# Transformer layer: causal attention with ALiBi rows, then routed top-two experts

A Trainium2 kernel in raw Bass, and a series of changes to it. Each change is traced through the code, then its result is given.

The kernel runs as four phases, one instruction stream per engine in each, ordered only by semaphores. `project` walks the tokens in 8 chunks of 512: it normalises them, projects q, k and v, splits q and k into three bf16 parts and stores these in DRAM, and in the later chunks the PE and the vector engine already work on early row-maxima items. `attend` runs 16 steps, one per batch element and group of four heads; `load_rows` stacks six partial products in `qs` and `ks`, `products` and `max_item` find the row maxima in `mpsum`, and `split_maxima`, `turned` and `maxima_rows` bring the negated maxima into rows 102 to 104 of `qs` before `scores` reads them. `experts` gathers routed rows through 71 tiles of gate, up and down products, and `combine` projects the attention output and adds the expert rows. `m_ready` and `m_taken` (preset to 2) count the maxima items in `ITEM_NO` order.

## The inputs

The reference program's inputs, by name, type and shape:

~~~text
L0_attn_x: float32 [4, 1024, 256]
L0_attn_Wq: float32 [256, 256]
L0_attn_Wk: float32 [256, 256]
L0_attn_Wv: float32 [256, 256]
L0_attn_Wo: float32 [256, 256]
L0_attn_bo: float32 [256]
L0_ffn_router_logits: float32 [256, 8]
L0_ffn_gating_einsum: float32 [8, 2, 256, 256]
L0_ffn_linear: float32 [8, 256, 256]
L0_ffn_per_expert_scale: float32 [8]
L0_ffn_router_scale: float32 [256]
~~~

## The kernel

This version passes the check below. Parts that the changes do not touch are left out, as marked.

~~~python
from contextlib import ExitStack
import concourse.bass as bass
from concourse import mybir
import math
import numpy as np
P = 128
F32 = mybir.dt.float32
BF16 = mybir.dt.bfloat16
I32 = mybir.dt.int32
U32 = mybir.dt.uint32
U16 = mybir.dt.uint16
ALU = mybir.AluOpType
ACT = mybir.ActivationFunctionType
AX_X = mybir.AxisListType.X
ds = bass.ds
B, S, D = 4, 1024, 256
NH, HD = 16, 16
TOK = B * S
NT = TOK // P
DH = D // P
NQ = NH // 4
NE, HID = 8, 256
CH = 512
NC = TOK // CH
XR = 4
NST = (2 * TOK + NE * (P - 1)) // P
LN_EPS, RMS_EPS = 1e-5, 1e-6
NEG = -1e30
KT = S // P
Q_PART = [0, 1, 2, 0, 1, 0]
K_PART = [0, 0, 0, 1, 1, 2]
R_ALIBI = 6 * HD
R_MAX = R_ALIBI + 6
ROWS = R_MAX + 3
VW = HD + 1
SCALE = float(HD) ** -0.5
UNITS = [
# ... lines 38 to 47 left out
NU = len(UNITS)
LOW_LAST, HIGH_FIRST = (2, 0), (2, 1)
DIAG = [[c for c, kt, q0, _ in u if q0 == kt * P] for u in UNITS]
MASKED = [sum(map(len, DIAG[:u])) for u in range(NU + 1)]
def pv_pieces(u):
    unit = UNITS[u]
    if u == LOW_LAST[0]:
        return ([unit[0]], 1), ([unit[1]], 2)
    diagonal = [(c, kt, q0, P) for c, kt, q0, _ in unit if q0 == kt * P]
    if diagonal:
        return ([(c + P, kt, q0 + P, w - P) for c, kt, q0, w in unit if w > P], 0), (diagonal, len(diagonal))
    (c, kt, q0, w), = unit
    return ([(c, kt, q0, w // 2)], 0), ([(c + w // 2, kt, q0 + w // 2, w // 2)], 0)
PV = [pv_pieces(u) for u in range(NU)]
PRING = 3
SRING = 3
RR = 8
AHEAD = 6
FIRST_ROWS = (B * NQ - 1, 5)
PAIRS = 2 * NU
PV_AT = [[] for _ in range(PAIRS)]
# ... lines 69 to 71 left out
PV_LAST = [[], []] + PV_AT[:-3] + [PV_AT[-3] + PV_AT[-2] + PV_AT[-1]]
ITEMS = []
# ... lines 74 to 77 left out
NI = len(ITEMS) + 1
LEAD = 8
def pair_items():
    first = NI - 1 - LEAD
    out = [[(1, LEAD + p)] for p in range(first)] + [[(2, k)] for k in range(LEAD)]
    out[first + 2].insert(0, (1, NI - 1))
    return out
PAIR_ITEMS = pair_items()
assert len(PAIR_ITEMS) == PAIRS and sum(map(len, PAIR_ITEMS)) == NI
COUNTS = "counts"
COUNT_AT = (1, 10)
SOFTMAX_AT = (1, 5)
MAP_FROM = 5
MAP_UNITS = (6, 7, 8, 9)
def item_orders():
    seq = [(0, k) for k in range(NI - 1)] + [(1, 0), (1, 1), (0, NI - 1)] + [(1, k) for k in range(2, LEAD)]
    for t in range(B * NQ):
        for p, pair in enumerate(PAIR_ITEMS):
            seq += [COUNTS] * ((t, p) == COUNT_AT) + [(t + j, k) for j, k in pair if t + j < B * NQ]
    return {item: n for n, item in enumerate(item for item in seq if item[1] != NI - 1)}
ITEM_NO = item_orders()
EARLY = {(3, 3 + k): (0, k) for k in range(3)}
EARLY |= {(4 + k // 5, 1 + k % 5): (0, 3 + k) for k in range(15)}
EARLY |= {(7, 1 + k): (1, k) for k in range(LEAD)}
N_EARLY = NI - 1 + LEAD
ROWS_AT = {(2, q): (0, (2 * q, 2 * q + 1)) for q in range(3)} | {(4 + k, 1): (1, (2 * k, 2 * k + 1)) for k in range(3)}
assert [ITEM_NO[item] for _, item in sorted(EARLY.items())] == list(range(N_EARLY))
def max_slot(n):
    return 0 if n < N_EARLY else (n - N_EARLY + 1) % 2
def score_slots():
    p, = [p for p, pair in enumerate(PAIR_ITEMS) if (1, NI - 1) in pair]
    seq = [("T", 0)] + [("S", 0, h) for h in range(4)]
    for n in range(1, B * NQ * NU):
        t, j = (n - 1) // NU, (n - 1) % NU + 1
        for h in range(4):
            seq.append(("S", n, h))
            if p // 2 + 1 == j and 2 * (p % 2) == h and t + 1 < B * NQ:
                seq.append(("T", t + 1))
    return seq, {user: i for i, user in enumerate(seq)}
SCORE_SEQ, SCORE_AT = score_slots()
def score_buffers():
    spread = SCORE_AT["S", NU * (B * NQ - 1) + 1, 0]
    buffer, was, last = {}, {}, {}
    for i, user in enumerate(SCORE_SEQ):
        k = i - spread
        if i == 0:
            buffer[user], was[user] = SRING + 2, None
            continue
        buffer[user] = i % SRING if k < 0 else SRING + k % 7 if k % 7 < 4 else (spread + k % 7 - 4) % SRING
        was[user] = last.get(buffer[user])
        last[buffer[user]] = user
    return buffer, was
SCORE_BUF, SCORE_WAS = score_buffers()
T_UNIT, T_HEAD = next((n, h) for (_, n, h), after in zip(SCORE_SEQ[1:], SCORE_SEQ[2:]) if after == ("T", 1))
def head_buffers(nc, ctx, stacks):
    sem = lambda name: ctx.enter_context(nc.semaphore(name))
    return {
        "qs": [stacks[0:ROWS, i, 0] for i in range(NQ)],
        "ks": [stacks[0:ROWS, i, 1] for i in range(NQ)],
        "stack_in": [sem(f"stack_in{i}") for i in range(NQ)],
        "const_in": sem("const_in"),
    }
STACK_DMAS = 2 * len(Q_PART)
def load_rows(sp, scratch, heads, b, hq, products):
    parts_of = scratch["qk"][hq]
    for r in products:
        for side, dst, part in ((0, heads["qs"][hq], Q_PART[r]), (1, heads["ks"][hq], K_PART[r])):
            src = parts_of[part, 4 * HD * side:4 * HD * (side + 1), S * b:S * (b + 1)]
            sp.dma_start(dst[HD * r:HD * (r + 1), :, :], src.rearrange("(h d) t -> d h t", d=HD)).then_inc(heads["stack_in"][hq], 16)
def load_quad(sp, scratch, heads, b, hq):
    load_rows(sp, scratch, heads, b, hq, range(len(Q_PART)))
class Room:
    def __init__(self, buffer):
        self.words, self.at = buffer, 0
    def __call__(self, shape, dt=F32):
        n = math.prod(shape[1:]) // (2 if dt is BF16 else 1)
        part = self.words[0:shape[0], self.at:self.at + n]
        self.at += n
        if dt is not F32:
            part = part.bitcast(dt)
        dims = "abcde"[:len(shape) - 1]
        return part.rearrange(f"p ({' '.join(dims)}) -> p {' '.join(dims)}", **dict(zip(dims, shape[1:])))
def project(nc, ctx, ins, scratch, keep, heads, ahead):
    sem = lambda name: ctx.enter_context(nc.semaphore(name))
# ... lines 162 to 207 left out
    RING = 2
    def chunks(eng, body):
        for c in range(NC):
            body(c, c % 2, c + 1 < NC, c // 2)
    x_rows = ins["x"].rearrange("(c t p) d -> c p t d", c=NC, p=P)
    xn_rows = scratch["xn"].rearrange("(c t p) d -> c p t d", c=NC, p=P)
    def on_sync(sp):
        for i in range(2):
# ... lines 216 to 223 left out
        sp.dma_start(w_qk[:, :, :, :], ins["w_qk"]).then_inc(weights_in, 16)
        for i in range(1, XR):
            sp.dma_start(x_in[:, i], x_rows[i]).then_inc(x_loaded[i], 16)
        def stores(c, par, load):
            sp.wait_ge(xn_ready, c + 1)
            sp.dma_start(xn_rows[ds(c, 1)].rearrange("a p t d -> (a p) t d"), xn[:, par]).then_inc(x_stored[par], 16)
            if load:
                sp.dma_start(x_in[:, c % XR], x_rows[c + XR]).then_inc(x_loaded[c % XR], 16)
            for q in range(NQ):
                sp.wait_ge(p3_ready, 4 * c + q + 1 + RING)
                sp.dma_start(scratch["qk"][q].rearrange("a p t -> p a t")[:, :, ds(CH * c, CH)],
                             parts[:, q]).then_inc(parts_stored[q], 16)
                if (c, q) == (NC - 1, 2):
                    ahead["maxima_rows"](sp, 0, 0)
                if (c, q) == (2, 0):
                    for j in range(NQ):
                        sp.wait_ge(parts_stored[j], 16 + 16 * 2)
                if (c, q) in ROWS_AT:
                    load_rows(sp, scratch, heads, 0, *ROWS_AT[c, q])
        sp.wait_ge(unused_set, 2)
        sp.dma_start(scratch["map"].rearrange("(p s) c -> p (s c)", p=P), unused[:, :, :].rearrange("p s c -> p (s c)")).then_inc(map_stored, 16)
        sp.dma_start(keep["escale"][:, :], ins["expert_scale"].partition_broadcast(P)).then_inc(map_stored, 16)
        for q in range(NQ):
            sp.dma_start(heads["qs"][q][R_ALIBI:R_MAX, :, :], ins["c_q"][q]).then_inc(heads["const_in"], 16)
            sp.dma_start(heads["ks"][q][R_ALIBI:ROWS, :, :], ins["c_k"]).then_inc(heads["const_in"], 16)
        for c in range(NC):
            stores(c, c % 2, c + XR < NC)
    def on_gpsimd(pool):
        pool.sem_inc(p3_ready, RING)
        pool.memset(ident[:, :], 0.0).then_inc(pool_step, 1)
        pool.memset(mhalf[:, :], -0.5).then_inc(const_set, 1)
# ... lines 255 to 257 left out
        for v in vals:
            pool.memset(v.rearrange("p t q h w -> p (t q h) w")[:, :, HD:VW], 1.0).then_inc(ones_set, 1)
        pool.wait_ge(const_set, 2)
        STEPS = 5
        def rstds(c, par):
            k = 1 + STEPS * c
            pool.wait_ge(mv_ready, c + 1)
            pool.sem_inc(passed, 1)
            pool.tensor_scalar(veps[:, par], mv[:, par, :, 1], LN_EPS, None, ALU.add).then_inc(pool_step, 1)
            pool.wait_ge(pool_step, k + 1)
            pool.tensor_tensor(rstd[:, par], veps[:, par], mhalf[:, 0:4], ALU.pow).then_inc(rstd_ready, 1)
            pool.wait_ge(rstd_ready, c + 1)
            pool.tensor_tensor(rsq[:, par], rstd[:, par], rstd[:, par], ALU.mult).then_inc(pool_step, 1)
            pool.wait_ge(pool_step, k + 2)
            pool.tensor_tensor(msq[:, par], rsq[:, par], mv[:, par, :, 1], ALU.mult).then_inc(pool_step, 1)
            pool.wait_ge(pool_step, k + 3)
            pool.tensor_scalar(msqe[:, par], msq[:, par], RMS_EPS, None, ALU.add).then_inc(pool_step, 1)
            pool.wait_ge(pool_step, k + 4)
            pool.tensor_tensor(rms[:, par], msqe[:, par], mhalf[:, 0:4], ALU.pow).then_inc(pool_step, 1)
            pool.wait_ge(pool_step, k + 5)
            if c >= 2:
                pool.wait_ge(v_taken, 4 * (c - 1) + RING)
            pool.tensor_scalar(rscaled[:, par], rms[:, par], float(D) ** -0.5, None, ALU.mult).then_inc(rms_ready, 1)
        pool.iota(unused[:, :, 0], pattern=[[0, NST]], base=0, channel_multiplier=1).then_inc(unused_set, 1)
        pool.iota(unused[:, :, 1], pattern=[[1, NST]], base=2 * TOK, channel_multiplier=NST).then_inc(unused_set, 1)
        for c in range(2):
            rstds(c, c)
        def body(c, par, nxt, i):
            if not nxt:
                ahead["split_maxima"](pool, 0)
            for q in range(NQ):
                pool.wait_ge(p2_ready, 4 * c + q + 1)
                pool.tensor_tensor(parts[:, q, 2], rest[:, q % 2], parts[:, q, 1], ALU.subtract).then_inc(p3_ready, 1)
            if c + 2 < NC:
                rstds(c + 2, par)
        mask = keep["mask"]
        pool.memset(mask[:, :], 0.0).then_inc(mask_set, 1)
        pool.wait_ge(mask_set, 1)
        pool.affine_select(out=mask[:, :], in_=mask[:, :], compare_op=ALU.is_ge, fill=NEG,
                           base=S - P, pattern=[[-1, S]], channel_multiplier=1).then_inc(mask_set, 1)
        early = keep["route"]
        pool.iota(early["rank_of"], pattern=[[-1, NE]], base=NE, channel_multiplier=0, allow_small_or_imprecise_dtypes=True).then_inc(mask_set, 1)
        pool.iota(early["tile_no"], pattern=[[1, NST], [0, NE]], base=0, channel_multiplier=0, allow_small_or_imprecise_dtypes=True).then_inc(mask_set, 1)
        pool.memset(early["reset"], 1.0).then_inc(mask_set, 1)
        pool.memset(early["ones"], 1.0).then_inc(mask_set, 1)
        pool.wait_ge(mask_set, 6)
        pool.memset(early["reset"][:, :, 0:1], 0.0).then_inc(mask_set, 1)
        pool.affine_select(out=early["tri"], in_=early["ones"], compare_op=ALU.is_gt, fill=0.0,
                           base=0, pattern=[[1, P]], channel_multiplier=-1).then_inc(mask_set, 1)
        for k in range(2):
# ... lines 308 to 311 left out
    def on_vector(dve):
        dve.sem_inc(rest_ready, RING)
        dve.sem_inc(ahead["m_taken"], ahead["RING"])
        def scale_router():
            dve.wait_ge(weights_in, 64)
            for dh in range(DH):
                last = dve.tensor_scalar(w_vr[:, dh, D:D + NE], w_vr[:, dh, D:D + NE], rscale[:, dh:dh + 1], None, ALU.mult)
            last.then_inc(rweight_set, 1)
        def early(c, place):
            if (c, place) in EARLY:
                t, k = EARLY[c, place]
                if ITEM_NO[t, k] == 0:
                    dve.wait_ge(mask_set, 12)
                ahead["max_item"](dve, t, t, k)
        def statistics(c, par):
            if c >= 2:
                dve.wait_ge(rms_ready, c - 1)
            dve.wait_ge(x_loaded[c % XR], 16 * (c // XR + 1))
            for t in range(4):
                last = dve.bn_stats(stats[:, par, t], x_in[:, c % XR, t])
            last.then_inc(dve_step, 1)
            dve.wait_ge(dve_step, c + 1)
            dve.sem_inc(passed, 1)
            for t in range(4):
                last = dve.bn_aggr(mv[:, par, t], stats[:, par, t])
            last.then_inc(mv_ready, 1)
# ... lines 338 to 346 left out
        normalise(0, 0, 0)
        scale_router()
        statistics(1, 1)
        def body(c, par, nxt, i):
            if nxt:
                normalise(c + 1, 1 - par, i + par)
            for q in range(NQ):
                n = 4 * c + q
                early(c, 1 + q)
                dve.wait_ge(p1_ready, n + 1)
                dve.wait_ge(p3_ready, n + 1)
                dve.tensor_tensor(rest[:, q % 2], qkpsum[:, q % 2], parts[:, q, 0], ALU.subtract).then_inc(rest_ready, 1)
            for place in range(5, 9):
                early(c, place)
            if c + 2 < NC:
                statistics(c + 2, par)
        chunks(dve, body)
    def on_scalar(act):
        act.sem_inc(v_taken, RING)
        def evacuate(c, par, dh):
            act.wait_ge(tp_ready, 2 * c + 1 + dh)
            act.activation(xT[:, par, dh], tpsum[:, dh], ACT.Copy).then_inc((xT0_ready, xT1_ready)[dh], 1)
        def first_part(c, q):
            act.wait_ge(qk_ready, 4 * c + q + 1)
            act.wait_ge(parts_stored[q], 16 * (c + 1))
            act.activation(parts[:, q, 0], qkpsum[:, q % 2], ACT.Copy).then_inc(p1_ready, 1)
        def second_part(c, q):
            act.wait_ge(rest_ready, 4 * c + q + 1 + RING)
            act.activation(parts[:, q, 1], rest[:, q % 2], ACT.Copy).then_inc(p2_ready, 1)
        for dh in range(DH):
            evacuate(0, 0, dh)
        act.wait_ge(ones_set, B)
        def body(c, par, nxt, i):
            first_part(c, 0)
            for q in range(1, NQ):
                first_part(c, q)
                second_part(c, q - 1)
            if not nxt:
                ahead["turned"](act, 0)
            if nxt:
                evacuate(c + 1, 1 - par, 0)
            second_part(c, NQ - 1)
            if nxt:
                evacuate(c + 1, 1 - par, 1)
            act.wait_ge(rms_ready, c + 1)
            for t in range(4):
                act.wait_ge(v_ready, 4 * c + t + 1)
                act.activation(vals[c // 2][:, 4 * par + t].rearrange("p q h w -> p (q h) w")[:, :, 0:HD],
                               vpsum[t % 2][:, 0:D].rearrange("p (g w) -> p g w", w=HD), ACT.Copy)
                act.activation(keep["logits"][:, 4 * c + t, :],
                               vpsum[t % 2][:, D:D + NE], ACT.Copy, scale=rscaled[:, par, t:t + 1]).then_inc(v_taken, 1)
        chunks(act, body)
    def on_tensor(pe):
        pe.wait_ge(const_set, 2)
        def transposes(c, par):
            pe.wait_ge(xn_ready, c + 1)
            for dh in range(DH):
                for t in range(4):
                    last = pe.transpose(tpsum[:, dh, t * P:(t + 1) * P], xn[:, par, t, dh * P:(dh + 1) * P], ident[:, :])
                last.then_inc(tp_ready, 1)
        transposes(0, 0)
        pe.wait_ge(weights_in, 64)
        pe.wait_ge(rweight_set, 1)
        def early(c, place):
            if (c, place) in EARLY:
                t, k = EARLY[c, place]
                if ITEM_NO[t, k] == 0:
                    pe.wait_ge(heads["const_in"], 16 * 2 * NQ)
                ahead["products"](pe, t, 0, t, k)
        def body(c, par, nxt, i):
            early(c, 0)
            pe.wait_ge(xT0_ready, c + 1)
            pe.wait_ge(xT1_ready, c + 1)
            for q in range(NQ):
                pe.wait_ge(rest_ready, 4 * c + q + 1)
                for dh in range(DH):
                    last = pe.matmul(qkpsum[:, q % 2], w_qk[:, dh, q], xT[:, par, dh], start=dh == 0, stop=dh == DH - 1)
                last.then_inc(qk_ready, 1)
                early(c, 1 + q)
                if (c, q) == (NC - 1, 2):
                    ahead["products"](pe, 0, 0, 0, NI - 1)
            if nxt:
                transposes(c + 1, 1 - par)
                early(c, 5)
            for t in range(4):
                pe.wait_ge(v_taken, 4 * c + t + 1)
                for dh in range(DH):
                    last = pe.matmul(vpsum[t % 2][:, 0:D + NE], xT[:, par, dh, t * P:(t + 1) * P], w_vr[:, dh],
                                     start=dh == 0, stop=dh == DH - 1)
                last.then_inc(v_ready, 1)
                if not nxt:
                    early(c, 5 + t)
        chunks(pe, body)
    stored = {"x": x_stored, "parts": parts_stored, "map": map_stored, "p3": p3_ready, "vt": v_taken, "rest": rest_ready, "iotas": mask_set}
    return {"sync": on_sync, "gpsimd": on_gpsimd, "scalar": on_scalar, "vector": on_vector, "tensor": on_tensor}, stored
def gather_rows(pool, scratch, keep, s):
    pool.indirect_dma_start(keep["rows"][:, s % RR], None, scratch["xn"],
                            bass.IndirectOffsetOnAxis(ap=keep["places"][:, s, 0:1].bitcast(U32), axis=0)).then_inc(keep["rows_in"][s % RR], 16)
def attend(nc, ctx, ins, scratch, keep, heads, stored):
    sb = lambda name, shape, dt=F32: ctx.enter_context(nc.sbuf_tensor(name, shape, dt))
    sem = lambda name: ctx.enter_context(nc.semaphore(name))
    qs, ks, vals, probs = heads["qs"], heads["ks"], keep["vals"], keep["probs"]
    junk = sb("junk", [P, 2, S], BF16)
    maxima = sb("maxima", [P, 2, 4, KT])
    mrest = sb("mrest", [P, 4 * KT])
    msplit = sb("msplit", [P, 3, 4 * KT], BF16)
    mparts = sb("mparts", [12 * KT, 2, P], BF16)
    ident_b = sb("ident_b", [P, P], BF16)
    room, early = keep["w_gu_room"], keep["route"]
    rank_of, tile_no, reset, ones, tri = (early[name] for name in ("rank_of", "tile_no", "reset", "ones", "tri"))
    logit, escale = keep["logits"][:, :, :], keep["escale"]
    hit, key, masked_l, expd, prob, picked = (room([P, NT, NE]) for _ in range(6))
# ... lines 459 to 469 left out
    mpsum, spsum, cpsum = keep["mpsum"], keep["spsum"], keep["cpsum"]
    stack_in = heads["stack_in"]
    mrow_in = [sem(f"mrow_in{i}") for i in range(NQ)]
    cleared = sem("cleared")
    passed = sem("passed3")
    m_ready = sem("m_ready")
    m_taken = sem("m_taken")
    t_ready = sem("t_ready")
    t_taken = sem("t_taken")
    max_step = sem("max_step")
    max_split = sem("max_split")
# ... lines 481 to 493 left out
    RING = 2
    def wait_apart(eng, sem, value):
        eng.wait_ge(sem, value)
        eng.sem_inc(passed, 1)
    def score_bank(user):
        i = SCORE_BUF[user]
        return spsum[:, i] if i < SRING else mpsum[:, (i - SRING) // 2, CH * ((i - SRING) % 2):CH * ((i - SRING) % 2 + 1)]
    def steps(eng, body):
        for t in range(B * NQ):
            body(t, t // NQ, t % NQ, lambda j, t=t: t + j < B * NQ)
    def quad(b, hq, j):
        return b + (hq + j) // NQ, (hq + j) % NQ
    def maxima_rows(sp, n, hq):
        sp.wait_ge(t_taken, n + 1)
        sp.dma_start(qs[hq][R_MAX:ROWS, :, :], mparts[:, hq % 2, :]).then_inc(mrow_in[hq], 16)
    def split_maxima(pool, t):
        top = maxima[:, t % 2].rearrange("p h q -> p (h q)")
        wait_apart(pool, m_taken, ITEM_NO[t, NI - 2] + 1 + RING)
        if t == 0:
            pool.tensor_scalar(ident_b[:, :], keep["ident"][:, :], 1.0, None, ALU.mult).then_inc(ident_set, 1)
        else:
            pool.wait_ge(t_ready, t)
        pool.tensor_scalar(msplit[:, 0], top, -1.0, None, ALU.mult).then_inc(max_step, 1)
# ... lines 517 to 523 left out
        pool.tensor_scalar(msplit[:, 2], mrest[:, :], -1.0, None, ALU.mult).then_inc(max_split, 1)
    def max_item(dve, t, hq, k):
        n = ITEM_NO[t, k]
        slot = max_slot(n)
        dve.wait_ge(m_taken, n + 1)
        if k == 0 and t >= 2:
            dve.wait_ge(max_split, t - 1)
        wait_apart(dve, m_ready, n + 1)
        for h, qt, c in ITEMS[k]:
            w = (qt + 1) * P
            last = dve.tensor_tensor_reduce(junk[:, n % RING, c:c + w], mpsum[:, slot, c:c + w], keep["mask"][:, S - w:S], 1.0, 3 * NEG,
                                            ALU.add, ALU.max, maxima[:, hq % 2, h, qt:qt + 1])
        last.then_inc(m_taken, 1)
    def turned(act, t):
        act.wait_ge(t_ready, t + 1)
        act.activation(mparts[:, t % 2, :], score_bank(("T", t))[0:12 * KT, 0:P], ACT.Copy).then_inc(t_taken, 1)
    def score_buffer(pe, *user):
        was = SCORE_WAS[user]
        if user == ("T", 0):
            pe.wait_ge(ident_set, 1)
        elif was is None and SCORE_BUF[user] >= SRING:
            pe.wait_ge(m_taken, max(ITEM_NO.values()) + 1 + RING)
        elif was and was[0] == "T":
            pe.wait_ge(t_taken, was[1] + 1)
        elif was:
            pe.wait_ge(exp_done, 4 * was[1] + was[2] + 1 + SRING)
    def products(pe, t, b, hq, k):
        if k == NI - 1:
            score_buffer(pe, "T", t)
            pe.wait_ge(max_split, t + 1)
            pe.matmul(score_bank(("T", t))[0:12 * KT, 0:P], msplit[:, :, :].rearrange("p j m -> p (j m)"), ident_b[:, :],
                      start=True, stop=True).then_inc(t_ready, 1)
            return
        n = ITEM_NO[t, k]
        slot = max_slot(n)
        if k == 0:
            pe.wait_ge(stack_in[hq], 16 * STACK_DMAS * (b + 1))
        pe.wait_ge(m_taken, n + 2 if n < N_EARLY else n + 1)
        for h, qt, at in ITEMS[k]:
            w = (qt + 1) * P
            for c in range(0, w, CH):
                e = min(w, c + CH)
                last = pe.matmul(mpsum[:, slot, at + c:at + e], qs[hq][0:R_MAX, h, qt * P:(qt + 1) * P], ks[hq][0:R_MAX, h, c:e],
                                 start=True, stop=True)
        last.then_inc(m_ready, 1)
    def project_over(act):
        for i in range(2):
            act.wait_ge(stored["x"][i], 16 + 16 * (NC // 2))
        for q in range(NQ):
            act.wait_ge(stored["parts"][q], 16 + 16 * NC)
        act.wait_ge(stored["p3"], 2 + 4 * NC)
    def on_sync(sp):
        load_quad(sp, scratch, heads, 0, 2)
        for i in range(2):
            sp.wait_ge(stored["x"][i], 16 + 16 * (NC // 2))
        for q in range(NQ):
            sp.wait_ge(stored["parts"][q], 16 + 16 * NC)
        sp.wait_ge(stored["map"], 32)
        def body(t, b, hq, has):
            if t == 0:
                maxima_rows(sp, 1, 1)
            if has(3):
                sp.wait_ge(pv_done, PRING + NU * t)
                load_quad(sp, scratch, heads, *quad(b, hq, 3))
            if t == B * NQ - 3:
                sp.wait_ge(pv_done, PRING + NU * t)
                for e in range(NE):
                    sp.dma_start(keep["w_down"][:, e * DH:(e + 1) * DH], ins["w_down"][:, e * DH:(e + 1) * DH]).then_inc(keep["w_down_in"], 16)
            if t > 0 and has(1):
                maxima_rows(sp, t + 1, (hq + 1) % NQ)
            if t == B * NQ - 2:
                sp.wait_ge(entries_out, 16 * 2 * NT)
                sp.dma_start(keep["places"][:, :, :].rearrange("p s c -> p (s c)"), scratch["map"].rearrange("(p s) c -> p (s c)", p=P)).then_inc(keep["places_in"], 16)
            if t == MAP_FROM:
                sp.wait_ge(routed, 1)
            if MAP_FROM <= t < MAP_FROM + NE:
                e = t - MAP_FROM
                sp.dma_start(keep["w_gu"][:, e * DH:(e + 1) * DH], ins["w_gu"][:, e * DH:(e + 1) * DH]).then_inc(keep["w_gu_in"], 16)
        steps(sp, body)
    def on_gpsimd(pool):
        def body(t, b, hq, has):
            for j in range(1, NU + 1):
                if j == NU and not has(1):
                    continue
                mask_unit(NU * t + j, j % NU)
                if (t, j) == FIRST_ROWS:
                    wait_apart(pool, pv_done, PRING + NU * (B * NQ - 2))
                    wait_apart(pool, keep["places_in"], 16)
                    for s in range(AHEAD):
                        gather_rows(pool, scratch, keep, s)
                if j == T_UNIT - 1 and has(1):
                    split_maxima(pool, t + 1)
                if j in MAP_UNITS and t >= MAP_FROM:
                    map_entries(NU * t + j, len(MAP_UNITS) * (t - MAP_FROM) + MAP_UNITS.index(j))
# ... lines 618 to 632 left out
        for i in range(2):
            wait_apart(pool, stored["x"][i], 16 + 16 * (NC // 2))
        wait_apart(pool, stored["map"], 32)
        mask_unit(0, 0)
        steps(pool, body)
    def on_vector(dve):
# ... lines 639 to 641 left out
            def settled():
                if steps[0]:
                    dve.wait_ge(dve_step, steps[0])
            def then(ins_):
                ins_.then_inc(dve_step, 1)
                steps[0] += 1
# ... lines 648 to 780 left out
        def count_item():
            n = ITEM_NO[COUNTS]
            dve.wait_ge(m_taken, n + 1)
            wait_apart(dve, m_ready, n + 1)
            for j in range(2):
                last = dve.tensor_copy(counts[j], mpsum[:, max_slot(n), CH * j:CH * j + NT * NE])
            last.then_inc(m_taken, 1)
        route = routing()
        def body(t, b, hq, has):
            for p in range(PAIRS):
                if (t, p) == COUNT_AT:
                    count_item()
                for j, k in PAIR_ITEMS[p]:
                    if has(j) and k < NI - 1:
                        max_item(dve, t + j, (hq + j) % NQ, k)
                if (t, p) == (0, 0):
                    dve.wait_ge(stored["vt"], 2 + 4 * NC)
                    dve.memset(cpsum[:, :], 0.0).then_inc(cleared, 1)
                if p % 2 == 1:
                    next(route, None)
        steps(dve, body)
    def on_scalar(act):
        act.sem_inc(exp_done, SRING)
        for i in range(2):
            act.wait_ge(stored["x"][i], 16 + 16 * (NC // 2))
        def exp(n, u, h):
            m = 4 * n + h
            act.wait_ge(s_ready, m + 1)
            if h == 0:
                act.wait_ge(pv_done, n + 1)
            act.activation(probs[:, u % PRING, h], score_bank(("S", n, h)), ACT.Exp, scale=SCALE).then_inc(exp_done, 1)
        for h in range(4):
            exp(0, 0, h)
        exp(1, 1, 0)
        def body(t, b, hq, has):
            for j in range(1, NU + 1):
                u, n = j % NU, NU * t + j
                if (t, j) == SOFTMAX_AT:
                    act.wait_ge(shifted, 1)
                    act.activation(expd, expd, ACT.Exp).then_inc(exp_ready, 1)
                if j < NU or has(1):
                    for h in range(1 if j == 1 else 0, 4):
                        exp(n, u, h)
                        if (j, h) == (T_UNIT, T_HEAD) and has(1):
                            turned(act, t + 1)
                        if (j, h) == (3 if has(1) else 4, 2):
                            if t == 0:
                                project_over(act)
                            act.wait_ge(low_done, t + 1)
                            act.activation(keep["ctxT"][:, ds(t, 1), 0:CH].rearrange("p a c -> p (a c)"), cpsum[:, :], ACT.Copy).then_inc(ctx_taken, 1)
            if has(1):
                exp(NU * t + NU + 1, 1, 0)
            if not has(1):
                stored["first_xT"](act)
            act.wait_ge(pv_done, NU * t + NU + PRING)
            act.activation(keep["ctxT"][:, ds(t, 1), CH:S].rearrange("p a c -> p (a c)"), cpsum[:, :], ACT.Copy).then_inc(ctx_taken, 1)
        steps(act, body)
    def on_tensor(pe):
# ... lines 839 to 841 left out
        def count_item():
            n = ITEM_NO[COUNTS]
            pe.wait_ge(both_ready, 1)
            pe.wait_ge(m_taken, n + 1)
            for j, which in enumerate((tri, ones)):
                last = pe.matmul(mpsum[:, max_slot(n), CH * j:CH * j + NT * NE], which, both,
                                 start=True, stop=True)
            last.then_inc(m_ready, 1)
        def scores(n, hq, u, h):
            score_buffer(pe, "S", n, h)
            for c, kt, q0, w in UNITS[u]:
                last = pe.matmul(score_bank(("S", n, h))[:, c:c + w], ks[hq][:, h, kt * P:(kt + 1) * P], qs[hq][:, h, q0:q0 + w],
                                 start=True, stop=True)
            last.then_inc(s_ready, 1)
        def weighted(t, b, hq, u, half):
            n = NU * t + u
            pieces, needs = PV[u][half]
# ... lines 859 to 876 left out
        pe.wait_ge(mrow_in[0], 16)
        pe.wait_ge(stored["rest"], 2 + 4 * NC)
        for h in range(4):
            if h == 1:
                pe.wait_ge(stored["vt"], 2 + 4 * NC)
            scores(0, 0, 0, h)
        def body(t, b, hq, has):
            for p in range(PAIRS):
                j = p // 2 + 1
                u, n = j % NU, NU * t + j
                b1, hq1 = quad(b, hq, 1) if j == NU else (b, hq)
                for h in (2 * (p % 2), 2 * (p % 2) + 1):
                    if j < NU or has(1):
                        if u == 0 and h == 0:
                            pe.wait_ge(mrow_in[hq1], 16 * (b1 + 1))
                        scores(n, hq1, u, h)
                    if h % 2 == 0:
                        if (t, p) == COUNT_AT:
                            count_item()
                        for ahead, k in PAIR_ITEMS[p]:
                            if has(ahead):
                                products(pe, t + ahead, *quad(b, hq, ahead), k)
                for u0, half in PV_AT[p] if has(1) else PV_LAST[p]:
                    if not has(1) and (u0, half) == (NU - 1, 0):
                        stored["first_rows"](pe)
                    weighted(t, b, hq, u0, half)
# ... lines 903 to 906 left out
def experts(nc, ctx, ins, scratch, keep, last_weights, attention):
    sem = lambda name: ctx.enter_context(nc.semaphore(name))
# ... lines 909 to 923 left out
    def on_sync(sp):
        sp.sem_inc(y_free, RR)
        sp.wait_ge(attention["pv_done"], PRING + NU * B * NQ)
        sp.dma_start(last_weights["w_o"][:, :, :], ins["w_o"]).then_inc(last_weights["in"], 16)
        sp.dma_start(last_weights["bias"][:, :], ins["bo"].partition_broadcast(P)).then_inc(last_weights["in"], 16)
# ... lines 929 to 932 left out
        def gather(s):
            if s >= RR:
                pool.wait_ge(tp_ready, s - RR + 1)
            gather_rows(pool, scratch, keep, s)
        def scatter(s):
            pool.wait_ge(y_ready, s + 1)
            pool.indirect_dma_start(scratch["y"], bass.IndirectOffsetOnAxis(ap=places[:, s, 1:2].bitcast(U32), axis=0),
                                    y[:, s % RR], None).then_inc(y_out[s % RR], 16)
        def landed(s):
            pool.wait_ge(y_out[s % RR], 16 * (s // RR + 1))
            pool.sem_inc(y_free, 1)
# ... lines 944 to 949 left out
    def xT_copy(act, s):
        act.wait_ge(tp_ready, s + 1)
        act.activation(xT[:, s % 2].rearrange("p a t -> p (a t)"), tp[:, s % 2, 0:D], ACT.Copy).then_inc(xT_ready, 1)
    def rows_T(pe, s):
        pe.wait_ge(rows_in[s % RR], 16 * (s // RR + 1))
        for dh in range(DH):
            last = pe.transpose(tp[:, s % 2, dh * P:(dh + 1) * P], rows[:, s % RR, dh * P:(dh + 1) * P], keep["ident"][:, :])
        last.then_inc(tp_ready, 1)
    def first_rows(pe):
        for s in range(2):
            rows_T(pe, s)
    def first_xT(act):
        for s in range(2):
            xT_copy(act, s)
    done["first_rows"], done["first_xT"] = first_rows, first_xT
    def on_scalar(act):
        def gelu(s):
            act.wait_ge(gu_ready, s + 1)
            act.activation(gate[:, s % 2], gu[:, s % 2, 0:HID], ACT.Gelu_apprx_tanh).then_inc(gate_ready, 1)
        def store(s):
            act.wait_ge(yp_ready, s + 1)
            act.wait_ge(y_free, s + 1)
            act.activation(y[:, s % RR], yp[:, s % 2, 0:D], ACT.Copy).then_inc(y_ready, 1)
        for s in range(NST):
            gelu(s)
            if s + 2 < NST:
                xT_copy(act, s + 2)
            if s >= 1:
                store(s - 1)
        store(NST - 1)
    def on_vector(dve):
        def weights(s):
            e = dve.value_load(keep["tile_expert"][0:1, s:s + 1], min_val=0, max_val=NE - 1)
            dve.tensor_copy(w_now[s % 2].rearrange("p a c -> p (a c)"), w_gu[:, ds(e * DH, DH)].rearrange("p a c -> p (a c)")).then_inc(w_ready, 1)
        dve.wait_ge(keep["w_gu_in"], 16 * NE)
        dve.wait_ge(attention["routed"], 1)
        dve.wait_ge(attention["m_taken"], max(ITEM_NO.values()) + 1 + attention["RING"])
        weights(0)
        weights(1)
        for s in range(NST):
            dve.wait_ge(gate_ready, s + 1)
            dve.tensor_tensor(hT[:, s % 2].rearrange("p a t -> p (a t)"), gu[:, s % 2, HID:2 * HID], gate[:, s % 2], ALU.mult).then_inc(hT_ready, 1)
            if s + 2 < NST:
                weights(s + 2)
    def on_tensor(pe):
        def expert_of(s):
            return pe.value_load(keep["tile_expert"][0:1, s:s + 1], min_val=0, max_val=NE - 1)
        def gate_up(s):
            pe.wait_ge(xT_ready, s + 1)
# ... lines 999 to 1004 left out
        def down(s, e):
# ... lines 1006 to 1011 left out
            last.then_inc(yp_ready, 1)
        pe.wait_ge(attention["routed"], 1)
        going = expert_of(0)
        for s in range(NST):
# ... lines 1016 to 1023 left out
        down(NST - 1, going)
    return {"sync": on_sync, "gpsimd": on_gpsimd, "scalar": on_scalar, "vector": on_vector, "tensor": on_tensor}, done
def combine(nc, ctx, ins, scratch, keep, last_weights, before, out):
    done_w = Room(keep["w_gu"][:, :, :].rearrange("p e h -> p (e h)"))
    done_stacks = Room(keep["stacks"][:, 0:2].rearrange("p i s h t -> p (i s h t)").bitcast(F32))
    sem = lambda name: ctx.enter_context(nc.semaphore(name))
    NP = NT // 2
    YR = 4
    LAG = 2
    AR = LAG + 2
    LOADS = 3
# ... lines 1035 to 1037 left out
    inv = done_w([P, 2, NH])
    ctxn = done_w([P, 2, NH, HD])
    ctxnT = done_w([P, 2, 2, D])
    yk = done_w([P, YR, 2, 2, D])
# ... lines 1042 to 1057 left out
    def on_sync(sp):
# ... lines 1059 to 1064 left out
        for m in range(RR):
            sp.wait_ge(before["y_out"][m], 16 * len(range(m, NST, RR)))
        sp.wait_ge(before["w_ready"], NST)
        for n in range(YR):
# ... lines 1069 to 1080 left out
        def with_bias(n):
            if n >= 2:
                pool.wait_ge(acc_ready, n - 1)
            pool.tensor_tensor(xb[:, n % 2], xr[:, 2 * n:2 * n + 2, :], bias[:, :].rearrange("p (a d) -> p a d", a=1).to_broadcast([P, 2, D]), ALU.add).then_inc(xb_ready, 1)
        def both_rows(n):
            pool.wait_ge(yw_ready, n + 1)
            if n >= 2:
                pool.wait_ge(pair_done, n - 1)
            pool.tensor_tensor(flat(y01[:, n % 2]), flat(yw[:, n % 2, 0]), flat(yw[:, n % 2, 1]), ALU.add).then_inc(y01_ready, 1)
# ... lines 1090 to 1131 left out
    def on_scalar(act):
        def turned(n):
            act.wait_ge(backT_ready, n + 1)
            if n >= 2:
                act.wait_ge(proj_ready, n - 1)
            act.activation(flat(ctxnT[:, n % 2]), backT[:, n % 2], ACT.Copy).then_inc(ctxnT_ready, 1)
        def weighted_rows(n):
            act.wait_ge(loaded[n % YR], 16 * LOADS * (n // YR + 1))
            if n >= 2:
                act.wait_ge(y01_ready, n - 1)
            for k in range(2):
                for t in range(2):
                    last = act.activation(yw[:, n % 2, k, t], yk[:, n % YR, k, t], ACT.Copy, scale=wts[:, n % YR, k, t:t + 1])
            last.then_inc(yw_ready, 1)
        for n in range(NP + LAG):
            if n < NP:
                turned(n)
            if n >= LAG:
                weighted_rows(n - LAG)
    def on_vector(dve):
        dve.wait_ge(w_in, 32)
        def normalise(n):
            dve.wait_ge(sumsT_ready, n + 1)
            heads = sumsT[:, :, :].rearrange("p t (h w) -> p t h w", w=32)
            for t in range(2):
                dve.reciprocal(inv[:, t], heads[:, t, :, HD]).then_inc(inv_ready, 1)
            if n > 0:
                dve.wait_ge(backT_ready, n)
# ... lines 1160 to 1188 left out
def build(nc, ins, out):
    with ExitStack() as ctx:
        sb = lambda name, shape, dt=F32: ctx.enter_context(nc.sbuf_tensor(name, shape, dt))
        keep = {
# ... lines 1193 to 1205 left out
            "w_down_in": ctx.enter_context(nc.semaphore("w_down_in")),
            "rows_in": [ctx.enter_context(nc.semaphore(f"rows_in{i}")) for i in range(RR)],
            "places_in": ctx.enter_context(nc.semaphore("places_in")),
            "w_gu_in": ctx.enter_context(nc.semaphore("w_gu_in")),
        }
        scratch = {
            "xn": nc.dram_tensor("xn_rows", [TOK, D], F32).ap(),
            "qk": nc.dram_tensor("qk_parts", [NQ, 3, P, TOK], BF16).ap(),
            "map": nc.dram_tensor("slot_map", [NST * P, 2], I32).ap(),
            "y": nc.dram_tensor("expert_rows", [2 * TOK + NST * P, D], F32).ap(),
# ... lines 1216 to 1230 left out
        banks = ctx.enter_context(nc.psum_tensor("banks", [P, 8, CH], F32))
# ... lines 1232 to 1235 left out
        last_weights = {"w_o": second_probs([P, DH, D]), "bias": second_probs([P, D]), "x": words(keep["stacks"][:, 2:4]).rearrange("p (t d) -> p t d", d=D),
                        "in": ctx.enter_context(nc.semaphore("wo_in")), "x_in": ctx.enter_context(nc.semaphore("x_rows_in"))}
# ... lines 1238 to 1246 left out
        def _(sp):
            projection["sync"](sp)
            attention["sync"](sp)
            tiles["sync"](sp)
            last["sync"](sp)
        @block.gpsimd
        def _(pool):
            projection["gpsimd"](pool)
            attention["gpsimd"](pool)
            tiles["gpsimd"](pool)
            last["gpsimd"](pool)
# ... lines 1258 to 1275 left out
def bf16_bits(a):
    bits = np.asarray(a, np.float32).view(np.uint32)
    return (bits >> 16).astype(np.uint16)
# ... lines 1279 to 1293 left out
def kernel(L0_attn_x, L0_attn_Wq, L0_attn_Wk, L0_attn_Wv, L0_attn_Wo, L0_attn_bo, L0_ffn_router_logits,
# ... lines 1295 to 1319 left out
    for name, a in arrays.items():
        ap = nc.dram_tensor(name, a.shape, mybir.dt.from_np(a.dtype), kind="ExternalInput").ap()
        ins[name[3:]] = ap.bitcast(BF16) if a.dtype == np.uint16 else ap
    out = nc.dram_tensor("out", (TOK, D), F32, kind="ExternalOutput").ap()
# ... lines 1324 to 1327 left out
~~~

## The check

Each version is built for the chip and then run in the instruction-level simulator with its race detector on. The run must end, and the outputs must be finite and agree with the reference within bounds. A version can fail by a data race (a PSUM bank conflict among them), a semaphore race, a deadlock, NaN or inf, wrong values, a read of memory that it has not written, or a refusal by the build. The simulator fills memory that was never written with NaN and refuses most reads of bytes that still belong to an earlier tile.

## Change 1, to the kernel above

~~~diff
--- before.py
+++ after.py
@@ -143,7 +143,7 @@
     for r in products:
         for side, dst, part in ((0, heads["qs"][hq], Q_PART[r]), (1, heads["ks"][hq], K_PART[r])):
             src = parts_of[part, 4 * HD * side:4 * HD * (side + 1), S * b:S * (b + 1)]
-            sp.dma_start(dst[HD * r:HD * (r + 1), :, :], src.rearrange("(h d) t -> d h t", d=HD)).then_inc(heads["stack_in"][hq], 16)
+            sp.dma_start(dst[r:R_ALIBI:len(Q_PART), :, :], src.rearrange("(h d) t -> d h t", d=HD)).then_inc(heads["stack_in"][hq], 16)
 def load_quad(sp, scratch, heads, b, hq):
     load_rows(sp, scratch, heads, b, hq, range(len(Q_PART)))
 class Room:
@@ -233,7 +233,7 @@
                 sp.wait_ge(p3_ready, 4 * c + q + 1 + RING)
                 sp.dma_start(scratch["qk"][q].rearrange("a p t -> p a t")[:, :, ds(CH * c, CH)],
                              parts[:, q]).then_inc(parts_stored[q], 16)
-                if (c, q) == (NC - 1, 2):
+                if (c, q) == (NC - 1, 1):
                     ahead["maxima_rows"](sp, 0, 0)
                 if (c, q) == (2, 0):
                     for j in range(NQ):
~~~

The change places the rows of each product r in qs and ks at every sixth partition instead of sixteen consecutive ones, and moves maxima_rows(sp, 0, 0) ahead of the last chunk's parts store for q = 2. Two things are to be checked: whether qs and ks still pair the same product and head dimension on every contracted partition, and whether t_taken reaches 1 without any store queued behind that wait.

`load_rows` now writes `dst[r:R_ALIBI:len(Q_PART), :, :]` on both sides, so head dimension d of product r lands on partition r + 6d of `qs` and of `ks`. With r from 0 to 5 and d from 0 to 15 these are partitions 0 to 95, each once. The stride stands in dim 0, from which the Trainium skill's DMA page takes the partition, and the matmuls read the rows whole. A quad still counts `STACK_DMAS` = 12. The same pairs are summed, in another order.

The moved call waits for `t_taken` at 1 with the stores for q = 2 and q = 3 behind it. `turned` follows `second_part` for q = 2 and needs the PE's transpose, hence `max_split` at 1. `split_maxima(pool, 0)` asks for `m_taken` at 20, the preset 2 plus items 0 to 17, all placed in chunks 3 to 6. `first_part` in chunk 7 waits for `parts_stored[q]` at 128, 16 below the 144 that `project_over` wants after eight stores, so chunk 6's store meets it. No step of the chain needs the two queued stores.

Verdict: it passes the check.

Result: the version passed the check.

## Change 2, to the kernel above

~~~diff
--- before.py
+++ after.py
@@ -96,14 +96,15 @@
             seq += [COUNTS] * ((t, p) == COUNT_AT) + [(t + j, k) for j, k in pair if t + j < B * NQ]
     return {item: n for n, item in enumerate(item for item in seq if item[1] != NI - 1)}
 ITEM_NO = item_orders()
-EARLY = {(3, 3 + k): (0, k) for k in range(3)}
-EARLY |= {(4 + k // 5, 1 + k % 5): (0, 3 + k) for k in range(15)}
-EARLY |= {(7, 1 + k): (1, k) for k in range(LEAD)}
+EARLY = {(4, place): (0, k) for k, place in enumerate((1, 2, 3, 4, 6))}
+EARLY |= {(5 + i, place): (0, 5 + 6 * i + k) for i in range(2) for k, place in enumerate((1, 2, 3, 4, 6, 7))}
+EARLY |= {(7, 1): (0, 17)} | {(7, 2 + k): (1, k) for k in range(LEAD)}
 N_EARLY = NI - 1 + LEAD
 ROWS_AT = {(2, q): (0, (2 * q, 2 * q + 1)) for q in range(3)} | {(4 + k, 1): (1, (2 * k, 2 * k + 1)) for k in range(3)}
 assert [ITEM_NO[item] for _, item in sorted(EARLY.items())] == list(range(N_EARLY))
+ALONE = ITEM_NO[EARLY[7, 5]]
 def max_slot(n):
-    return 0 if n < N_EARLY else (n - N_EARLY + 1) % 2
+    return 0 if n < ALONE else (n - ALONE + 1) % 2
 def score_slots():
     p, = [p for p, pair in enumerate(PAIR_ITEMS) if (1, NI - 1) in pair]
     seq = [("T", 0)] + [("S", 0, h) for h in range(4)]
@@ -233,7 +234,7 @@
                 sp.wait_ge(p3_ready, 4 * c + q + 1 + RING)
                 sp.dma_start(scratch["qk"][q].rearrange("a p t -> p a t")[:, :, ds(CH * c, CH)],
                              parts[:, q]).then_inc(parts_stored[q], 16)
-                if (c, q) == (NC - 1, 2):
+                if (c, q) == (NC - 1, 3):
                     ahead["maxima_rows"](sp, 0, 0)
                 if (c, q) == (2, 0):
                     for j in range(NQ):
@@ -283,11 +284,11 @@
         for c in range(2):
             rstds(c, c)
         def body(c, par, nxt, i):
-            if not nxt:
-                ahead["split_maxima"](pool, 0)
             for q in range(NQ):
                 pool.wait_ge(p2_ready, 4 * c + q + 1)
                 pool.tensor_tensor(parts[:, q, 2], rest[:, q % 2], parts[:, q, 1], ALU.subtract).then_inc(p3_ready, 1)
+                if (c, q) == (NC - 1, 0):
+                    ahead["split_maxima"](pool, 0)
             if c + 2 < NC:
                 rstds(c + 2, par)
         mask = keep["mask"]
@@ -356,10 +357,12 @@
                 dve.wait_ge(p1_ready, n + 1)
                 dve.wait_ge(p3_ready, n + 1)
                 dve.tensor_tensor(rest[:, q % 2], qkpsum[:, q % 2], parts[:, q, 0], ALU.subtract).then_inc(rest_ready, 1)
-            for place in range(5, 9):
+            for place in (5, 6):
                 early(c, place)
             if c + 2 < NC:
                 statistics(c + 2, par)
+            for place in (7, 8, 9):
+                early(c, place)
         chunks(dve, body)
     def on_scalar(act):
         act.sem_inc(v_taken, RING)
@@ -381,10 +384,10 @@
             for q in range(1, NQ):
                 first_part(c, q)
                 second_part(c, q - 1)
-            if not nxt:
-                ahead["turned"](act, 0)
             if nxt:
                 evacuate(c + 1, 1 - par, 0)
+            else:
+                ahead["turned"](act, 0)
             second_part(c, NQ - 1)
             if nxt:
                 evacuate(c + 1, 1 - par, 1)
@@ -423,11 +426,10 @@
                     last = pe.matmul(qkpsum[:, q % 2], w_qk[:, dh, q], xT[:, par, dh], start=dh == 0, stop=dh == DH - 1)
                 last.then_inc(qk_ready, 1)
                 early(c, 1 + q)
-                if (c, q) == (NC - 1, 2):
-                    ahead["products"](pe, 0, 0, 0, NI - 1)
             if nxt:
                 transposes(c + 1, 1 - par)
-                early(c, 5)
+            else:
+                ahead["products"](pe, 0, 0, 0, NI - 1)
             for t in range(4):
                 pe.wait_ge(v_taken, 4 * c + t + 1)
                 for dh in range(DH):
@@ -436,6 +438,9 @@
                 last.then_inc(v_ready, 1)
                 if not nxt:
                     early(c, 5 + t)
+                elif t % 2 == 0:
+                    early(c, 6 + t // 2)
+            early(c, 9)
         chunks(pe, body)
     stored = {"x": x_stored, "parts": parts_stored, "map": map_stored, "p3": p3_ready, "vt": v_taken, "rest": rest_ready, "iotas": mask_set}
     return {"sync": on_sync, "gpsimd": on_gpsimd, "scalar": on_scalar, "vector": on_vector, "tensor": on_tensor}, stored
@@ -558,7 +563,9 @@
         slot = max_slot(n)
         if k == 0:
             pe.wait_ge(stack_in[hq], 16 * STACK_DMAS * (b + 1))
-        pe.wait_ge(m_taken, n + 2 if n < N_EARLY else n + 1)
+        pe.wait_ge(m_taken, n + 2 if n < ALONE else n + 1)
+        if n == ALONE:
+            pe.wait_ge(t_taken, 1)
         for h, qt, at in ITEMS[k]:
             w = (qt + 1) * P
             for c in range(0, w, CH):
~~~

The change reschedules the early maxima items, gives both mpsum slots to items from ALONE on, and moves the first quad's split, transpose and row load later. Two things are to be checked: whether every write to mpsum slot 1 from ALONE on follows turned's read of the transposed maxima there, and whether the last chunk's waits on m_taken, max_split, t_ready and t_taken can all be met in program order.

`turned` reads `score_bank(("T", 0))`, buffer 5, which is the first half of `mpsum` slot 1. `ALONE` is 21: items 0 to 20 use slot 0, items 21, 23 and 25 slot 1. Before item 21 the PE waits for `t_taken` at 1, and every later write stands behind that wait in its program. From there item n waits for `m_taken` at n + 1, which with the preset 2 means items through n - 2, from item 22 on the last item in its slot. Slot 1 is rewritten only after `turned` has read it.

In chunk 7 the vector engine takes items 17 to 20 at places 1 to 4, so the PE's items 18 to 20 find `m_taken` at 20, 21 and 22. The pool calls `split_maxima` after its q = 0 subtraction; `m_taken` at 20 needs no item after 17. `max_split` lets the PE transpose, after all four `w_qk` products, and raise `t_ready`. `second_part` for q = 2, ahead of `turned`, needs `rest` of q = 2 and through it `p3_ready` at 31, the pool's q = 0 subtraction. `t_taken` then frees item 21 and the sync queue. Places 5 to 9 take items 21 to 25, and each wait is met.

Verdict: it passes the check.

Result: the version passed the check.

## Change 3, on top of change 2

~~~diff
--- before.py
+++ after.py
@@ -234,7 +234,7 @@
                 sp.wait_ge(p3_ready, 4 * c + q + 1 + RING)
                 sp.dma_start(scratch["qk"][q].rearrange("a p t -> p a t")[:, :, ds(CH * c, CH)],
                              parts[:, q]).then_inc(parts_stored[q], 16)
-                if (c, q) == (NC - 1, 3):
+                if (c, q) == (NC - 1, 2):
                     ahead["maxima_rows"](sp, 0, 0)
                 if (c, q) == (2, 0):
                     for j in range(NQ):
~~~

The change makes the sync queue issue maxima_rows(sp, 0, 0) after the last chunk's parts store for q = 2 instead of q = 3. Two things are to be checked: whether t_taken can reach 1 while the last store of parts[:, 3] is still queued behind that wait, and whether mparts is complete and rows R_MAX:ROWS of qs[0] are free when the moved DMA runs.

The moved call stands behind the last store of `parts[:, 2]` and ahead of that of `parts[:, 3]`. `t_taken` is raised by `turned`, which the scalar engine issues in chunk 7 before `second_part(c, NQ - 1)`. It waits for `t_ready`; the PE's transpose follows the four `w_qk` products and waits for `ident_set` and `max_split`, both raised by `split_maxima(pool, 0)` after the pool's q = 0 subtraction. That call wants `m_taken` at 20, the preset 2 plus items 0 to 17, and item 17 is taken at place 1 of chunk 7. `first_part` for q = 3 waits for `parts_stored[3]` at 128, 16 below the 144 of `project_over`, so it counts chunk 6's store. The chain completes with the q = 3 store still queued.

`turned` fills `mparts[:, 0, :]` in the activation that increments `t_taken`, and `maxima_rows` waits for 1 before it reads those bytes. Its target is rows 102 to 104 of `qs[0]`. `load_rows` writes rows 0 to 95, `c_q` fills 96 to 101, and `products` reads `0:R_MAX`, ending at 101. `scores` reads all rows only after `pe.wait_ge(mrow_in[0], 16)`, which this DMA raises. The source is complete and the rows are free.

Verdict: it passes the check.

Result: the version passed the check.

## Change 4, on top of change 2

~~~diff
--- before.py
+++ after.py
@@ -287,8 +287,6 @@
             for q in range(NQ):
                 pool.wait_ge(p2_ready, 4 * c + q + 1)
                 pool.tensor_tensor(parts[:, q, 2], rest[:, q % 2], parts[:, q, 1], ALU.subtract).then_inc(p3_ready, 1)
-                if (c, q) == (NC - 1, 0):
-                    ahead["split_maxima"](pool, 0)
             if c + 2 < NC:
                 rstds(c + 2, par)
         mask = keep["mask"]
@@ -357,7 +355,7 @@
                 dve.wait_ge(p1_ready, n + 1)
                 dve.wait_ge(p3_ready, n + 1)
                 dve.tensor_tensor(rest[:, q % 2], qkpsum[:, q % 2], parts[:, q, 0], ALU.subtract).then_inc(rest_ready, 1)
-            for place in (5, 6):
+            for place in range(5, 9):
                 early(c, place)
             if c + 2 < NC:
                 statistics(c + 2, par)
~~~

The change removes the call of split_maxima(pool, 0) from the pool's chunk loop and widens the vector engine's first loop over late places from (5, 6) to 5 through 8. Two things are to be checked: whether msplit is written and max_split incremented for the first quad before products waits on it, and whether on_vector issues max_item once per item in ITEM_NO order, so that m_taken counts items.

The removed line called `split_maxima` with t = 0, the case that raises `ident_set`; the other printed call passes `t + 1`. `score_buffer` makes the PE wait for `ident_set` at 1 ahead of the first transpose, so the PE would stop there. That point lies after chunk 7's `w_qk` products, and the fault at the second place is met before it.

The vector engine's body now runs places 5 to 8 ahead of `statistics`, and the kept loop runs 7, 8 and 9 after it. `EARLY[5, 7]` is `(0, 10)`, so `max_item` for item 10 is issued twice; chunk 4 has no place 7. The first issue brings `m_taken` to 13, the preset 2 plus items 0 to 10. Item 11, at `(6, 1)`, also lies in slot 0, because 11 is below `ALONE` = 21, and `products` asks only for `m_taken` at n + 2 = 13. The PE is then free to overwrite slot 0. The second issue waits for `m_taken` and `m_ready` at 11, both already met, and reads slot 0 again. Nothing orders that read against item 11's matmuls in the same `mpsum` slot: a data race, which the Trainium skill's PSUM page calls a bank collision.

Verdict: it fails with a data race.

Result: the version failed with a data race.

~~~text
PsumBankConflict: PSUM bank conflict (core 0): DVE READ(banks) and the earlier PE WRITE(banks) both use PSUM bank 0, partitions 0-31, and nothing orders them: the earlier instruction is PE instruction #184 and engine DVE is only synchronized with PE instructions through #179. Two engines may not access one 2048-byte PSUM bank within the same 32-partition quadrant at the same time, reads included and whether or not their bytes overlap (here partitions 0-127 on PE and 0-127 on DVE): the bank is one single-ported RAM per partition and the hardware does not arbitrate. On trn2 the NEFF runs to completion and NRT reports TRAINIUM_NC_ERROR_TYPE_PSUM_COLLISION (NRT_EXEC_COMPLETED_WITH_ERR, code 1004), a colliding read can return corrupted data and a colliding Activation or DVE write is mostly dropped; measured for every pairing of a PE write, an Activation read or write and a DVE read or write in one block, clean across quadrants and across banks. Order the two with a semaphore wait, or put them on different banks. (neuron-cc's scheduler fences such pairs, in a pass concourse does not run; Tile serializes the accesses to each PSUM bank.)
[cut]
~~~
